# A change to a kernel

A Trainium2 kernel in raw Bass. Each change is traced through the code before it is run; then its result is given, and at the end why.

## The reference

~~~python
import numpy as np
import jax
import jax.numpy as jnp
def _softmax(x, axis=-1):
    return jax.nn.softmax(x, axis=axis)
def _gelu(x):
    return jax.nn.gelu(x, approximate=True)
def _silu(x):
    return jax.nn.silu(x)
def _sigmoid(x):
    return jax.nn.sigmoid(x)
def _layernorm(x, axis=-1, eps=1e-05):
    m = jnp.mean(x, axis=axis, keepdims=True)
    v = jnp.var(x, axis=axis, keepdims=True)
    return (x - m) / jnp.sqrt(v + eps)
def _scatter_add(tgt, idx, src, axis=0):
    return tgt.at[idx].add(src)
def _segment_sum(src, seg, n):
    return jax.ops.segment_sum(src, seg, n)
kernel_name = 'mk_adj_preln_d2_adj_r2_2010b6'
def setup_inputs(seed: int=0):
    np.random.seed(seed)
    _w = jnp.asarray
    def _rec_inputs():
        import jax
        import jax.numpy as jnp
        _gk = jax.random.key(seed)
        x = -0.000929 + 1 * jax.random.normal(jax.random.fold_in(_gk, 1), (8192, 64), jnp.float32)
        _a = jax.random.bernoulli(jax.random.fold_in(_gk, 2), 0.000244141, (8192, 8192))
        _a = jnp.logical_or(_a, jnp.swapaxes(_a, -1, -2))
        _a = jnp.logical_or(_a, jnp.eye(8192, dtype=bool))
        _af = _a.astype(jnp.float32)
        _af = _af * jax.random.uniform(jax.random.fold_in(_gk, 3), (8192, 8192), jnp.float32, 0.05, 1)
        adj = _af
        return (x, adj)
    x, adj = _rec_inputs()
    def _L0_gnn_setup():
        import jax, jax.numpy as jnp
        import numpy as np
        P_DROP = 0.1
        key = jax.random.key(seed)
        k1, k2, k3 = jax.random.split(key, 3)
        N, D = (8192, 64)
        x = jax.random.normal(k1, (N, D), dtype=jnp.float32)
        adj = jax.random.uniform(k2, (N, N), dtype=jnp.float32)
        u = jax.random.uniform(k3, (N, D), dtype=jnp.float32)
        return {'x': x, 'adj': adj, 'u': u}
    _L0_gnn_all = _L0_gnn_setup()
    _L0_gnn_in = {k: v for k, v in _L0_gnn_all.items() if k in ('u',)}
    del _L0_gnn_all
    def _L1_gnn_setup():
        import jax, jax.numpy as jnp
        import numpy as np
        N = 8192
        F_IN = 64
        F_OUT = 64
        key = jax.random.key(seed)
        k1, k2, k3 = jax.random.split(key, 3)
        inp = jax.random.normal(k1, (N, F_IN), dtype=jnp.float32)
        adj = jax.random.uniform(k2, (N, N), dtype=jnp.float32)
        limit = np.sqrt(6.0 / (F_IN + F_OUT)).astype(np.float32)
        W = jax.random.uniform(k3, (F_IN, F_OUT), dtype=jnp.float32, minval=-limit, maxval=limit)
        b = jnp.zeros((F_OUT,), dtype=jnp.float32)
        return {'input': inp, 'adj': adj, 'W': W, 'b': b}
    _L1_gnn_all = _L1_gnn_setup()
    _L1_gnn_in = {k: v for k, v in _L1_gnn_all.items() if k in ('W', 'b')}
    del _L1_gnn_all
    return {'x': x, 'adj': adj, 'L0_gnn_u': _L0_gnn_in['u'], 'L1_gnn_W': _L1_gnn_in['W'], 'L1_gnn_b': _L1_gnn_in['b']}
def reference(x, adj, L0_gnn_u, L1_gnn_W, L1_gnn_b):
    import jax
    import jax.numpy as jnp
    def _L0_gnn_ref(x, adj, u):
        import jax, jax.numpy as jnp
        import numpy as np
        P_DROP = 0.1
        keep = (u >= P_DROP).astype(x.dtype)
        x_drop = x * keep / (1.0 - P_DROP)
        return jnp.matmul(adj, x_drop)
    def _L1_gnn_ref(input, adj, W, b):
        import jax, jax.numpy as jnp
        import numpy as np
        N = 8192
        F_IN = 64
        F_OUT = 64
        h = input @ W
        out = adj @ h + b
        return out
    h = jnp.maximum(_layernorm(x, axis=-1), 0.0)
    x = x + _L0_gnn_ref(h, adj, L0_gnn_u)
    h = jnp.maximum(_layernorm(x, axis=-1), 0.0)
    x = x + _L1_gnn_ref(h, adj, L1_gnn_W, L1_gnn_b)
    return x
_drawn_inputs = setup_inputs
def setup_inputs(seed=0):
    import zlib
    import numpy as np
    out = dict(_drawn_inputs(seed))
    spreads = {'L1_gnn_b': (0.0, 0.1)}
    factors = {}
    for name, (base, spread) in spreads.items():
        noise = np.random.default_rng([zlib.crc32(name.encode()), seed]).standard_normal(out[name].shape)
        drawn = base * np.exp(spread * noise) if base else spread * noise
        out[name] = jnp.asarray(drawn.astype(out[name].dtype))
    for name, factor in factors.items():
        out[name] = (out[name] * factor).astype(out[name].dtype)
    return out
~~~

## The kernel

This version passes the check below. Parts that the changes do not touch are left out, as marked.

~~~python
import concourse.bass as bass
from concourse import mybir
from contextlib import ExitStack
P = 128
N = 8192
D = 64
BLK = 512
BLOCKS = N // BLK
TILES = BLK // P
HALVES = 2
HALF_BLK = BLK // HALVES
# ... lines 12 to 24 stand in the diff
BOTH_NODES = 2
TERMS = [(1, BOTH_NODES, A11_B11, True), (1, 1, S2_T2, True), (1, 1, S3_T3, True),
         (2, BOTH_NODES, A11_B11, True), (2, BOTH_NODES, S1_T1, True), (2, BOTH_NODES, S2_T2, True),
         (2, BOTH_NODES, S4_B22, False)]
# ... lines 29 to 31 left out
class Load:
    def __init__(self, kind, i, k):
        self.kind, self.i, self.k = kind, i, k
        self.size = 0.5 if kind == "top" and i == 0 else 1.0
        self.first = self.until = None
    def offset(self, i):
        return i % 2 * HALF_TILES * BLK if self.kind == "top" and self.i else 0
class Item:
    def __init__(self, kind, operands, k, row=None, unit=None, tiles=range(TILES)):
        self.kind, self.operands, self.k, self.row, self.unit, self.tiles = kind, operands, k, row, unit, tiles
        self.steps = 2 if kind == "one" else 3.5 if kind == "seven" else len(tiles)
        self.needs = k + 2 if tiles.stop == TILES or k else 1
# ... lines 44 to 186 stand in the diff
        for load in t.loads():
            if load.first is None:
                load.first = n
                loads.append(load)
            load.until = n
    sevens = [t for t in items if t.kind == "seven"]
    loads.sort(key=lambda load: load.first - (SEVEN_LOAD if items[load.first].kind == "seven" else 0))
    free, holder, count = [-1] * SLOTS, [None] * SLOTS, [0] * SLOTS
    for n, load in enumerate(loads):
        load.slot = min(range(SLOTS), key=lambda q: free[q])
        assert free[load.slot] < min(later.first for later in loads[n:]), "a block needs a slot that is still held"
        count[load.slot] += 1
        load.before, load.arrived = holder[load.slot], 16 * count[load.slot]
        holder[load.slot], free[load.slot] = load, load.until
    released = -1
# ... lines 202 to 210 stand in the diff
    for n, t in enumerate(items):
        if t.unit is not None:
            for half in range(2):
                if t.kind in ("one", "seven") or (t.kind == "both" and half != t.row % 2) \
                        or (t.kind == "mix" and half == 1):
                    unit_items[t.unit][half].append(n)
# ... lines 217 to 228 stand in the diff
        elif t.kind == "ahead":
            t.sum = Sum(t.row // 2, t.row % 2, n)
            t.sum.ahead = t.row
            sums.append(t.sum)
        elif t.kind in ("both", "seven"):
            if (t.row, t.kind) not in row_sum:
                row_sum[t.row, t.kind] = Sum(t.row // 2, t.row % 2, n)
                row_sum[t.row, t.kind].seven = t.row if t.kind == "seven" else None
                sums.append(row_sum[t.row, t.kind])
# ... lines 238 to 255 stand in the diff
    q_before = None
# ... lines 257 to 278 stand in the diff
    END = len(items)
    assert sorted(ahead_done) == list(range(1, BLOCKS))
    last = items[-1]
    assert last.kind == "pair" and last.sum.first == last.sum.last == END - 1 and finals[-1] == last.sum.p
# ... lines 283 to 290 left out
    def unit_tiles(m):
        tiles = width(m) // P
        at = tile_of(row_of(m), m * HALF_TILES if m < HALVES else 0)
# ... lines 294 to 296 left out
    with ExitStack() as ctx:
# ... lines 298 to 305 left out
        w_twice = sb("w_twice", [P, D + 1])
        bias = w_twice[:, D:D + 1]
        eps = sb("eps", [P, 2])
        quarters = sb("quarters", [P, QUARTERS, TILES // 2, HALF_BLK])
        mixed = sb("mixed", [P, SEVEN_SETS, 4, TILES // 2, D])
# ... lines 311 to 317 stand in the diff
        row_sums = ctx.enter_context(nc.psum_tensor("row_sums", [P, 2, BLK], f32))
        banks = ctx.enter_context(nc.psum_tensor("banks", [P, SUM_BANKS + SEVEN_BANKS, BLK], f32))
        centred = [banks[:, n, :] for n in range(SUM_BANKS + SEVEN_BANKS)] + [row_sums[:, 1, :]]
        centred = [bank.rearrange("p (t d) -> p t d", d=D) for bank in centred]
        block_arrived = [sem(f"block_arrived{n}") for n in range(SLOTS)]
        x_arrived = [sem(f"x_arrived{n}") for n in range(len(PARTS))]
        u_arrived = [sem(f"u_arrived{n}") for n in range(len(PARTS))]
        weights_arrived = sem("weights_arrived")
# ... lines 326 to 335 left out
        used = sem("used")
# ... lines 337 to 341 left out
        seven_mixed = sem("seven_mixed")
# ... lines 343 to 345 left out
        sum_added = sem("sum_added")
# ... lines 347 to 374 left out
        def _(sp):
            for n, (p0, p1) in enumerate(PARTS):
                t = slice(2 * p0 * TILES, 2 * p1 * TILES)
                sp.dma_start(x1[:, p0:p1, :], x[:, p0:p1, :]).then_inc(x_arrived[n], 16)
                sp.dma_start(u_sb[:, t, :], u[:, t, :]).then_inc(u_arrived[n], 16)
            for load in loads:
                if load.before is not None:
                    sp.wait_ge(used, load.before.until + 1)
# ... lines 383 to 388 left out
                elif load.kind == "top":
                    to, of = blocks[:, slot, :], adj[(2 * i + k) * BLOCKS, :, :]
                elif i == 0:
                    to = blocks[:, slot, :].rearrange("p (h c) -> p h c", h=HALVES)
                    of = adj[0:BLOCKS].rearrange("(h a) p (b c) -> a b p h c", h=HALVES, b=2)[k // 2, k % 2]
                else:
                    to, of = blocks[:, slot, :], adj[i * BLOCKS + k, :, :]
                sp.dma_start(to, of).then_inc(block_arrived[slot], 16)
# ... lines 397 to 400 left out
            for part in range(2):
                sp.wait_ge(finished_taken, PAIRS + part)
                sp.dma_start(out[:, last.sum.p, nodes_of(part)], x1[:, last.sum.p, nodes_of(part)])\
                    .then_inc(stored, 16)
            sp.wait_ge(stored, 16 * (PAIRS + 1))
        @block.gpsimd
# ... lines 407 to 414 stand in the diff
                half = centring[(1 - n) * D:(2 - n) * D, n * D:(n + 1) * D]
                nc.gpsimd.memset(half, -1.0 / D).then_inc(centring_made, 1)
            for n in range(2):
# ... lines 418 to 422 left out
        def _(act):
# ... lines 424 to 426 left out
                    .then_inc(x_squared, 1)
            def deviation_x(p):
                t = pair_tiles(p)
# ... lines 430 to 435 stand in the diff
            for p in range(PAIRS):
                squares_x(p)
                deviation_x(p)
            for m in range(UNITS):
                s = row_of(m)
                tiles = width(m) // P
# ... lines 442 to 449 left out
                if m == 0:
                    act.wait_ge(weights_arrived, 32)
# ... lines 452 to 456 left out
        def _(dve):
            def sum_squares_x(p):
                t = pair_tiles(p)
                dve.wait_ge(x_squared, p + 1)
                nc.vector.tensor_reduce(square[:, t], features[:, t, D:2 * D], AX.X, ALU.add).then_inc(x_summed, 1)
# ... lines 462 to 481 left out
            def unit_of_layer_1(m):
                s, tiles = row_of(m), width(m) // P
                shape = [P, tiles, D]
                mine, sums_of_row = turned[:, 0:tiles, :], x1_of(m)
                mean, var, std = total2[:, 0:tiles], square2[:, 0:tiles], dev2[:, 0:tiles]
                power = row_sums[:, m % 2, 0:tiles * D].rearrange("p (t d) -> p t d", d=D)
                dve.wait_ge(used, max(unit_last[m].values()) + 1)
                if s:
                    dve.wait_ge(sum_added, max(ahead_done[s], seven_done.get(s, 0)))
                for half in unit_last[m]:
                    row_steps[0] += 1
                    found = row_sums[half * D:(half + 1) * D, m % 2, 0:width(m)]
                    nc.vector.tensor_tensor(sums_of_row, sums_of_row, found, ALU.add).then_inc(row_summed, 1)
                    dve.wait_ge(row_summed, row_steps[0])
                if m:
                    dve.wait_ge(row_placed, m * (P // SQ))
                    dve.wait_ge(row_placed_act, m * (P // SQ))
                nc.vector.transpose(row_sums[x1_half(s), m % 2, 0:width(m)], sums_of_row).then_inc(row_turned, 1)
                dve.wait_ge(row_turned, m + 1)
                base = x1_half(s).start
                part = row_sums[base:base + SQ, m % 2, 0:width(m)].rearrange("p (t a f) -> p t a f", t=tiles, f=SQ)
                for a in range(P // SQ):
                    nc.vector.tensor_copy(turned[a * SQ:(a + 1) * SQ, 0:tiles, 0:SQ], part[:, :, a, :])\
                        .then_inc(row_placed, 1)
                dve.wait_ge(row_placed, (m + 1) * (P // SQ))
                dve.wait_ge(row_placed_act, (m + 1) * (P // SQ))
                link2(nc.vector.tensor_reduce(mean, mine, AX.X, ALU.add))
                link2(nc.vector.scalar_tensor_tensor(out=mine, in0=mean.unsqueeze(2).to_broadcast(shape),
                                                     scalar=-1.0 / D, in1=mine, op0=ALU.mult, op1=ALU.add))
                link2(nc.vector.tensor_tensor(power, mine, mine, ALU.mult))
                nc.vector.tensor_reduce(var, power, AX.X, ALU.add).then_inc(h2_summed, 1)
                dve.wait_ge(h2_dev, m + 1)
                link2(nc.vector.reciprocal(var, std))
                nc.vector.scalar_tensor_tensor(
                    out=features[:, unit_tiles(m), D:2 * D], in0=mine, scalar=0.0,
                    in1=var.unsqueeze(2).to_broadcast(shape), op0=ALU.max, op1=ALU.mult)\
                    .then_inc(h2_ready, 1)
            def make_quarters(t):
                a11, a12, a21, a22 = (quarter(t, nodes, tiles) for nodes in range(2) for tiles in range(2))
# ... lines 521 to 534 stand in the diff
                dve.wait_ge(seven_made, 4 * t.nth + 1)
                nc.vector.tensor_tensor(combined(t, 1), combined(t, 0), a11, ALU.subtract).then_inc(seven_made, 1)
            def make_last_quarter(t):
                if t.nth:
                    dve.wait_ge(used, sevens[t.nth - 1].n + 1)
# ... lines 540 to 552 stand in the diff
                    if nodes != BOTH_NODES:
                        to, found = to[:, nodes_of(nodes)], found[:, nodes_of(column)]
                    elif shared:
                        to = to.rearrange("p (h c) -> p h c", h=2)
                        found = found[:, nodes_of(column)].unsqueeze(1).to_broadcast([D, 2, HALF_BLK])
                    nc.vector.tensor_tensor(to, to, found, ALU.add).then_inc(sum_added, 1)
            def add_sum(q):
                at = slice(0, P) if q.half is None else slice(q.half * D, (q.half + 1) * D)
                dve.wait_ge(used, q.last + 1)
                if q.earlier:
                    dve.wait_ge(sum_added, q.earlier)
                else:
                    dve.wait_ge(xd_ready, PAIRS)
                mine = acc[at, q.p, :]
                if q.opens:
                    nc.vector.tensor_copy(mine, banks[at, q.bank, :]).then_inc(sum_added, 1)
                else:
                    nc.vector.tensor_tensor(mine, mine, banks[at, q.bank, :], ALU.add).then_inc(sum_added, 1)
                if q.ahead is not None:
                    at = slice((1 - q.half) * D, (2 - q.half) * D)
                    mine = x1[at, q.p, :]
                    nc.vector.tensor_tensor(mine, mine, banks[at, q.bank, :], ALU.add).then_inc(sum_added, 1)
            def pair_of_rows(p):
# ... lines 576 to 578 left out
                if n == 0:
                    dve.wait_ge(biased, UNITS)
                left, right = x1[:, p, 0:half], x1[:, p, half:BLK]
                nc.vector.tensor_tensor(left, left, bank[:, 0, 0:half], ALU.add).then_inc(rows_ready, 1)
# ... lines 583 to 592 left out
            def add_last(part):
                dve.wait_ge(last_summed, part + 1)
                dve.wait_ge(sum_added, last.sum.earlier + part)
                mine = acc[:, last.sum.p, nodes_of(part)]
                nc.vector.tensor_tensor(mine, mine, banks[:, last_bank(part), nodes_of(part)], ALU.add)\
                    .then_inc(sum_added, 1)
            def last_pair_of_rows(part):
                mine = x1[:, last.sum.p, nodes_of(part)]
                dve.wait_ge(finished_ready, PAIRS + part)
                nc.vector.tensor_tensor(mine, mine, final_banks(PAIRS - 1 + part)[:, 0, 0:BLK // 2], ALU.add)\
# ... lines 603 to 616 stand in the diff
            if END - 2 in final_end:
                pair_of_rows(final_end[END - 2])
            add_last(1)
# ... lines 620 to 622 left out
        def _(pe):
            def arrived(t):
                for load in t.loads():
                    if load.first == t.n:
                        pe.wait_ge(block_arrived[load.slot], load.arrived)
            def pieces(operand, k, j):
                i, loads = operand
                if i:
                    at = loads[0].offset(i) + (j % HALF_TILES if loads[0].kind == "top" else j) * BLK
                    return [(slice(0, BLK), blocks[:, loads[0].slot, at:at + BLK])]
                found = []
                for half in range(HALVES):
                    at = ((half if loads[0].kind == "again" else k % 2) * TILES + j) * HALF_BLK
# ... lines 636 to 639 left out
            def layer_1(t, operand, k, j, half, last):
                at = slice(half * D, (half + 1) * D)
                (nodes, tile), = pieces(operand, k, j)
# ... lines 643 to 649 stand in the diff
                    half, at = j % 2, j * HALF_BLK
                    done = nc.tensor.matmul(row_sums[half * D:(half + 1) * D, t.unit % 2, 0:HALF_BLK],
                                            features[:, tile_of(t.k + j // TILES, j % TILES), 0:D],
# ... lines 653 to 656 left out
            def layer_1_ahead(t, j, half):
                at = slice(half * D, (half + 1) * D)
# ... lines 659 to 661 left out
            def layer_2(t, operand, j, half):
                at = slice(half * D, (half + 1) * D)
# ... lines 664 to 666 left out
                                        stop=t.n == t.sum.last and j == t.tiles[-1])
            def layer_2_of_row_0(t, n):
                for q in (2 * n, 2 * n + 1):
# ... lines 670 to 676 stand in the diff
                b11, b12, b21, b22 = (features_of(t, tiles, layer) for tiles in range(2) for layer in (1, 2))
                t1, t2, t3, t4 = (mixed[:, t.set, n, :, :] for n in range(4))
                opens, closes = t.n == t.sum.first, t.n == t.sum.last
                def product(to, of, by, j, first=False):
                    bank, half, column = to
                    return nc.tensor.matmul(banks[half * D:(half + 1) * D, SUM_BANKS + bank, nodes_of(column)],
                                            by[:, j, :], of[:, j, :], start=opens and first and j == 0,
                                            stop=closes and j == 1, skip_group_check=True)
                def of_layer_1(half, nodes, of, by, j):
                    nc.tensor.matmul(row_sums[half * D:(half + 1) * D, t.unit % 2, nodes_of(nodes)], by[:, j, :],
# ... lines 687 to 693 stand in the diff
                for j in range(2):
                    of_layer_1(j, 0, a12, b21, j)
                pe.wait_ge(seven_made, 4 * t.nth + 2)
# ... lines 697 to 699 left out
                pe.wait_ge(seven_made, 4 * t.nth + 4)
                for j in range(2):
                    product(S2_T2, s2, t2, j)
                    done = product(S4_B22, s4, b22, j)
# ... lines 704 to 709 left out
            def multiply(t):
# ... lines 711 to 715 left out
                if t.sum is not None:
                    pe.wait_ge(h2_ready, t.needs)
                    if t.n == t.sum.first and t.sum.before is not None:
                        pe.wait_ge(sum_added, t.sum.before.done)
# ... lines 720 to 724 left out
                else:
                    for j in t.tiles:
                        if t.kind == "one":
                            done = layer_1(t, t.operands[0], t.k, j, j % 2, j >= TILES - 2)
                        elif t.kind == "both":
                            layer_1(t, t.operands[0], t.k, j, 1 - s % 2, j == TILES - 1)
                            done = layer_2(t, t.operands[0], j, s % 2)
                        elif t.kind == "ahead":
                            layer_1_ahead(t, j, 1 - s % 2)
                            done = layer_2(t, t.operands[0], j, s % 2)
                        elif t.kind == "pair":
                            lower(t, j)
                            done = layer_2(t, t.operands[1], j, 1)
                        else:
                            lower(t, j)
                            done = layer_1(t, t.operands[1], t.k1, j, 1, j == TILES - 1)
                done.then_inc(used, 1)
            def finish(n, r, c, bank, acc_of):
                return nc.tensor.matmul(final_banks(n)[c * D:(c + 1) * D, bank, 0:acc_of.shape[1]],
                                        w_twice[r * D:(r + 1) * D, 0:D], acc_of, start=True, stop=True)
            def finish_pair(p):
# ... lines 746 to 752 stand in the diff
                pe.wait_ge(sum_added, closing[pair_end[p]].done)
                for part in range(2):
                    for r in range(2):
                        done = finish(n, r, 1 - r if part == 0 else r, part,
                                      acc[r * D:(r + 1) * D, p, nodes_of(part)])
                done.then_inc(finished_ready, 1)
            def multiply_last(part):
                if part == 0:
                    pe.wait_ge(h2_ready, last.needs)
                    pe.wait_ge(sum_added, last.sum.before.done)
                    arrived(last)
                else:
                    pe.wait_ge(sum_added, last.sum.earlier)
# ... lines 766 to 775 left out
                done.then_inc(last_summed, 1)
            def finish_last(part):
                pe.wait_ge(rows_ready, 2 * (PAIRS - 2 + part))
                pe.wait_ge(finished_taken, PAIRS - 2 + part)
                pe.wait_ge(sum_added, last.sum.earlier + 1 + part)
                for r in range(2):
                    done = finish(PAIRS - 1 + part, r, 1 - r, 0, acc[r * D:(r + 1) * D, last.sum.p, nodes_of(part)])
                done.then_inc(finished_ready, 1)
            pe.wait_ge(centring_made, 5)
            for p in range(PAIRS):
# ... lines 786 to 791 left out
                done.then_inc(x_centred, 1)
# ... lines 793 to 802 left out
def kernel(x, adj, L0_gnn_u, L1_gnn_W, L1_gnn_b):
# ... lines 804 to 809 left out
    left = blocks[0].reshape(PAIRS, 2, P, TILES, HALVES, HALF_BLK).transpose(4, 0, 2, 1, 3, 5)
    top = blocks[2:, 0].reshape(PAIRS - 1, 2, P, HALVES, HALF_TILES, BLK).transpose(0, 3, 2, 1, 4, 5)
    blocks = np.ascontiguousarray(blocks).reshape(BLOCKS, BLOCKS, P, TILES * BLK)
    blocks[0] = left.reshape(BLOCKS, P, TILES * BLK)
    blocks[2:, 0] = top.reshape(BLOCKS - 2, P, TILES * BLK)
    blocks = blocks.reshape(BLOCKS * BLOCKS, P, TILES * BLK)
    by_feature = np.asarray(x).reshape(PAIRS, 2, BLK, D)[:, ::-1].transpose(1, 3, 0, 2)
# ... lines 817 to 823 stand in the diff
    bass_gnn(nc, *args, out)
    r = run_bass_kernel_spmd(nc, [{f"in_{name}": a for name, a in arrays.items()}], core_ids=[0])
    rows = r.results[0]["out"].reshape(2, D, PAIRS, BLK)[::-1]
    return np.ascontiguousarray(rows.transpose(2, 0, 3, 1)).reshape(N, D)
~~~

## The check

Each version is built for the chip and then run in the instruction-level simulator with its race detector on. The run must end, and the outputs must be finite and agree with the reference within bounds. A version can fail by a data race, a semaphore race, a deadlock, NaN or inf, wrong values, a read of memory that it has not written, or a refusal by the build. The simulator fills memory that was never written with NaN and refuses most reads of bytes that still belong to an earlier tile.

## Change 1, to the kernel above

~~~diff
--- before.py
+++ after.py
@@ -12,13 +12,28 @@
 HALF_TILES = TILES // HALVES
 UNITS = BLOCKS + 1
 PAIRS = BLOCKS // 2
-KEPT = 2
-SLOTS = 16
-AHEAD_ROWS, AHEAD_TO = 2, BLOCKS
-SEVEN_FROM = 4
-SEVEN_LOAD, SEVEN_MADE, SEVEN_SETS, QUARTERS, SEVENS = 2, 3, 2, 5, 12
+SLOTS = 18
+SEVEN_LOAD, SEVEN_MADE, SEVEN_SETS, QUARTERS = 2, 3, 2, 5
 SUM_BANKS, SEVEN_BANKS = 4, 2
-STEP, BLOCK_LOAD, LANDING, MARGIN, H2_LEAD, SEVEN_OFF, LATE_OFF = 0.858, 2.49, 1.6, 8.0, 8.0, (12.0, 8.0), (14.0, 30.0)
+ORDER = """
+h0 h2 h4 h6 h8 h10 h12 h14 i6 i8 i10 i12 t1 t2 t3 t4 t5 t6 t7 t8 t9 t10 t11 t12 t13 t14 t15 i14 i4 i2 i0 o1.6
+o1.7 o1.8 o1.9 o1.10 m0.5 u1 u2 u3 u4 u5 u6 u7 u8 u9 u10 u11 u12 u13 u14 u15 o1.11 o1.12 o1.13 o1.14 o1.15
+o1.4 o1.3 o1.2 o1.1 o2.6 o2.7 o2.8 o2.9 p0.1 b2.1 a3.1 a4.1 a5.1 a6.1 a7.1 o2.10 a8.1 o2.11 a9.1 o2.12 a10.1
+o2.13 o2.14 a11.1 o2.15 a12.1 o2.5 a13.1 o2.4 a14.1 o2.3 a15.1 o2.2 o3.7 o3.8 o3.9 o3.10 o3.11 o3.12 m2.6 b3.2
+p0.2 o3.13 a10.2 o3.14 a11.2 o3.15 a12.2 o3.5 o3.4 o3.3 o4.8 a13.2 o4.9 o4.10 a14.2 o4.11 o4.12 a15.2 o4.13
+s4.3 p2.3 p0.3 o4.14 s4.2 o4.15 o4.7 o4.6 o4.5 o4.4 o5.9 o5.10 o5.11 o5.12 o5.13 o5.14 m4.8 s5.4 p2.4 p0.4
+s5.2 o5.15 s5.3 o5.7 o5.6 o5.5 o6.10 o6.11 o6.12 o6.13 o6.14 o6.15 s6.5 p4.5 p2.5 s6.2 s6.3 o6.9 s6.4 o6.8
+o6.7 o6.6 o7.11 o7.12 o7.13 o7.14 r0.5 m6.10 s7.6 p4.6 s7.2 s7.3 o7.15 s7.4 o7.9 s7.5 o7.8 o7.7 o8.12 o8.13
+o8.14 o8.15 r2.6 s8.7 p6.7 p4.7 s8.2 s8.3 s8.4 o8.11 s8.5 o8.10 s8.6 o8.9 o8.8 o9.13 o9.14 r0.6 o9.15 o9.11
+m8.12 s9.8 s9.2 p6.8 s9.3 s9.4 s9.5 s9.6 r2.7 o9.10 s9.7 o9.9 o10.14 r0.7 o10.15 o10.13 r4.8 s10.9 p8.9 s10.3
+p6.9 s10.4 s10.5 o10.12 s10.6 s10.7 o10.11 s10.8 r2.8 o10.10 o11.15 r0.8 o11.13 r4.9 m10.14 s11.10 s11.3 p8.10
+s11.4 s11.5 s11.6 o11.12 r2.9 s11.7 s11.8 s11.9 o11.11 r0.9 o12.15 r6.10 o12.14 r4.10 s12.11 s12.3 p10.11
+s12.4 p8.11 s12.5 s12.6 s12.7 o12.13 r2.10 s12.8 s12.9 s12.10 o12.12 r0.10 r6.11 o13.14 r4.11 r2.11 m12.15
+s13.3 s13.12 s13.4 p10.12 s13.5 s13.6 s13.7 s13.8 s13.9 o13.13 s13.10 s13.11 r0.11 r8.12 o14.15 r6.12 r4.12
+s14.13 s14.3 p12.13 s14.4 s14.5 p10.13 s14.6 s14.7 s14.8 s14.9 r2.12 s14.10 o14.14 s14.11 s14.12 r0.12 r8.13
+r6.13 r4.13 m14.15 s15.3 s15.4 b15.14 s15.5 s15.6 p12.14 s15.7 s15.8 s15.9 s15.10 r2.13 s15.11 s15.12 s15.13
+r0.13 r10.14 r8.14 r6.14 r4.14 r2.14 r0.14 p14.15 p12.15 r10.15 r8.15 r6.15 r4.15 r2.15 r0.15
+"""
 PARTS = [(0, PAIRS // 2), (PAIRS // 2, PAIRS)]
 PART_OF = [n for n, (p0, p1) in enumerate(PARTS) for _ in range(p0, p1)]
 A11_B11, S2_T2, S1_T1, S4_B22, S3_T3 = (0, 0, 0), (0, 0, 1), (1, 0, 0), (0, 1, 0), (0, 1, 1)
@@ -44,143 +59,48 @@
         self.sum = None
     def loads(self):
         return [load for _, loads in self.operands for load in loads]
+    def sum_needs(self):
+        return None if self.kind == "one" else self.needs
 class Sum:
     def __init__(self, p, half, n):
-        self.p, self.half, self.first, self.ahead, self.seven = p, half, n, None, None
-def stays(i, k):
-    return k <= i // 2 * 2 + 1 + KEPT
-def merged(queues, windows):
-    total = sum(t.steps * STEP for q in queues for t in q)
-    done, now, out = [0] * len(queues), 0.0, []
-    while any(d < len(q) for d, q in zip(done, queues)):
-        best = None
-        for n, q in enumerate(queues):
-            if done[n] == len(q):
-                continue
-            begin, end = windows[n][0], max(total - windows[n][1], windows[n][0] + 1.0)
-            if now < begin and any(d < len(r) and now >= w[0] for d, r, w in zip(done, queues, windows)):
-                continue
-            at = begin + (end - begin) * (done[n] + 0.5) / len(q)
-            if best is None or at < best[0]:
-                best = (at, n)
-        t = queues[best[1]][done[best[1]]]
-        done[best[1]] += 1
-        out.append(t)
-        now += t.steps * STEP
-    return out
-class Order:
-    def __init__(self):
-        self.whole = {}
-        self.left = [[Load("left", half, pair) for pair in range(PAIRS)] for half in range(HALVES)]
-        self.top = [[Load("top", p, half) for p in range(PAIRS)] for half in range(HALVES)]
-        self.waiting = []
-    def operand(self, i, k):
+        self.p, self.half, self.first, self.ahead, self.seven, self.rest_of = p, half, n, None, None, None
+def ordered():
+    whole = {}
+    left = [[Load("left", half, pair) for pair in range(PAIRS)] for half in range(HALVES)]
+    top = [[Load("top", p, half) for p in range(PAIRS)] for half in range(HALVES)]
+    def operand(i, k):
         if i == 0:
-            return i, [self.left[half][k // 2] for half in range(HALVES)]
-        return i, [self.whole.setdefault((i, k), Load("whole", i, k))]
-    def one(self, s, k):
-        return Item("one", [self.operand(s, k)], k, s, s + 1)
-    def both(self, s, k):
-        spread = k * max(0, s - SEVENS) // s != (k + 1) * max(0, s - SEVENS) // s
-        whole = s < SEVEN_FROM or spread or (s, k) == (BLOCKS - 1, BLOCKS - 2)
-        return Item("both" if whole else "seven", [self.operand(s, k)], k, s, s + 1)
-    def layer_1_of(self, s):
-        far = [j for j in range(s, BLOCKS) if not stays(s, j)]
-        near = [j for j in range(s, BLOCKS) if stays(s, j)]
-        return [self.one(s, j) for j in far + near[::-1]]
-    def layer_1_of_half(self, half):
-        near = [pair for pair in range(PAIRS) if stays(0, 2 * pair)]
-        far = [pair for pair in range(PAIRS) if not stays(0, 2 * pair)]
-        return [Item("one", [(0, [self.left[half][pair]])], 2 * pair, 0, half)
-                for pair in (near + far if half == 0 else far + near[::-1])]
-    def layer_2_of(self, k, ones):
-        late = []
-        if k % 2 == 0:
-            other = ones.pop(0)
-            late.append(Item("mix", [self.operand(k, k), other.operands[0]], k, k + 1, k + 2))
-            late[-1].k1 = other.k
-        if 0 < k < BLOCKS - 1:
-            late.append(self.both(k + 1, k))
-        for p in range(PAIRS - 1, -1, -1):
-            if 2 * p + 1 <= k:
-                if stays(2 * p, k):
-                    late.append(Item("pair", [self.operand(2 * p, k), self.operand(2 * p + 1, k)], k))
-                else:
-                    again = [(i, [Load("again", i, k)]) for i in (2 * p, 2 * p + 1)]
-                    self.waiting.append((min(k + 2, BLOCKS), Item("pair", again, k)))
-        return late
-    def first_rows(self):
-        items, kept, more, ready, here = [], [], [], [], set()
-        array = transfer = 0.0
-        self.taken = set()
-        for unit in range(AHEAD_ROWS + HALVES):
-            s = unit - 1
-            if unit < HALVES:
-                own = self.layer_1_of_half(unit)
-            else:
-                ones = self.layer_1_of(s)
-                own = [self.both(s, j) for j in range(1, s - 1) if (s, j) not in self.taken]
-                for t in self.layer_2_of(s - 1, ones):
-                    (kept if all(load in here for load in t.loads()) else more).append(t)
-                own += ones
-            if 1 <= unit <= HALVES:
-                half = unit - 1
-                for i in range(1, BLOCKS):
-                    tiles = range(half * HALF_TILES, (half + 1) * HALF_TILES)
-                    more.append(Item("ahead", [(i, [self.top[half][i // 2]])], 0, i, None, tiles))
-                    self.taken.add((i, 0))
-            if unit > HALVES:
-                for i in range(s + 1, AHEAD_TO):
-                    more.append(Item("ahead", [self.operand(i, s - 1)], s - 1, i))
-            while own or any(t.unit == unit for t in kept + more):
-                kept_now = [t for t in kept if t.needs <= len(ready) and ready[t.needs - 1] <= array]
-                more_now = [t for t in more if ready[t.needs - 1] <= array]
-                if kept_now and (array < transfer + BLOCK_LOAD + LANDING or not (own or more_now)):
-                    t = kept_now[0]
-                elif more_now and (not own or array < transfer + BLOCK_LOAD + LANDING + MARGIN):
-                    t = more_now[0]
-                elif own:
-                    t = own[0]
-                else:
-                    array = min(ready[t.needs - 1] for t in kept + more)
-                    continue
-                for queue in (kept, more, own):
-                    if t in queue:
-                        queue.remove(t)
-                if t.kind == "ahead":
-                    self.taken.add((t.row, t.k))
-                for load in t.loads():
-                    if load not in here:
-                        here.add(load)
-                        transfer += BLOCK_LOAD * load.size
-                        array = max(array, transfer + LANDING)
-                array += t.steps * STEP
-                items.append(t)
-            ready.append(array + H2_LEAD)
-        for t in [t for t in more if t.k == 0 and t.kind == "ahead"]:
-            items.append(t)
-            more.remove(t)
-        return items, kept + [t for t in more if t.kind != "ahead"]
-    def items(self):
-        items, left = self.first_rows()
-        for s in range(AHEAD_ROWS + 1, BLOCKS + 1):
-            ones = self.layer_1_of(s)
-            both = left + [self.both(s, j) for j in range(s - 1) if s < BLOCKS and (s, j) not in self.taken]
-            left = []
-            late = self.layer_2_of(s - 1, ones)
-            again = [t for at, t in self.waiting if at <= s]
-            if s == BLOCKS:
-                items += [t for t in again if t.k < s - 1] + late + [t for t in again if t.k == s - 1]
-            else:
-                work = STEP * sum(t.steps for t in ones + both + late)
-                loads = BLOCK_LOAD * (len(ones) + len(both) + 1)
-                again = again[:max(0, int((0.97 * work - loads) / (2 * BLOCK_LOAD - 4 * STEP * 0.97)))]
-                items += merged([both, ones, again, late], [SEVEN_OFF, (0, 0), (0, 0), LATE_OFF])
-            self.waiting = [w for w in self.waiting if w[1] not in again]
-        assert not self.waiting
-        return items
+            return i, [left[half][k // 2] for half in range(HALVES)]
+        return i, [whole.setdefault((i, k), Load("whole", i, k))]
+    items = []
+    for word in ORDER.split():
+        kind, numbers = word[0], [int(number) for number in word[1:].split(".")]
+        if kind in "hi":
+            k, half = numbers[0], "hi".index(kind)
+            items.append(Item("one", [(0, [left[half][k // 2]])], k, 0, half))
+        elif kind in "tu":
+            i, half = numbers[0], "tu".index(kind)
+            tiles = range(half * HALF_TILES, (half + 1) * HALF_TILES)
+            items.append(Item("ahead", [(i, [top[half][i // 2]])], 0, i, None, tiles))
+        elif kind == "m":
+            k, j = numbers
+            items.append(Item("mix", [operand(k, k), operand(k + 1, j)], k, k + 1, k + 2))
+            items[-1].k1 = j
+        elif kind == "p":
+            i, k = numbers
+            items.append(Item("pair", [operand(i, k), operand(i + 1, k)], k))
+        elif kind == "r":
+            i, k = numbers
+            items.append(Item("pair", [(n, [Load("again", n, k)]) for n in (i, i + 1)], k))
+        elif kind == "a":
+            i, k = numbers
+            items.append(Item("ahead", [operand(i, k)], k, i))
+        else:
+            i, k = numbers
+            items.append(Item({"o": "one", "b": "both", "s": "seven"}[kind], [operand(i, k)], k, i, i + 1))
+    return items
 def plan():
-    items = Order().items()
+    items = ordered()
     loads = []
     for n, t in enumerate(items):
         t.n = n
@@ -202,9 +122,20 @@
     for load in loads:
         released = max(released, load.before.until if load.before else -1)
         load.released = released
+    sets, mixes = [None] * SEVEN_SETS, 0
     for n, t in enumerate(sevens):
-        t.nth, t.set = n, n % SEVEN_SETS
-        t.at = max(t.n - SEVEN_MADE, t.loads()[0].released, sevens[n - SEVEN_SETS].n if n >= SEVEN_SETS else 0)
+        t.nth, t.mixed_after, t.mixes = n, None, True
+        for q in range(SEVEN_SETS):
+            if sets[q] is not None and sets[q].k == t.k:
+                t.set, t.mixes = q, False
+        if t.mixes:
+            t.set = min(range(SEVEN_SETS), key=lambda q: sets[q].n if sets[q] else -1)
+            t.mixed_after = sets[t.set]
+            mixes += 1
+        t.mixed = 4 * mixes if t.mixes else sets[t.set].mixed
+        sets[t.set] = t
+        t.at = max(t.n - SEVEN_MADE, t.loads()[0].released, sevens[n - 2].n if n >= 2 else 0,
+                   t.mixed_after.n if t.mixed_after else 0)
         t.at_last = max(t.at, sevens[n - 1].n if n else 0)
         assert t.at_last < t.n
     unit_items = {m: [[], []] for m in range(UNITS)}
@@ -217,12 +148,24 @@
     unit_first = {m: {half: h[0] for half, h in enumerate(halves) if h} for m, halves in unit_items.items()}
     unit_last = {m: {half: h[-1] for half, h in enumerate(halves) if h} for m, halves in unit_items.items()}
     unit_end = {max(t.n for t in items if t.unit == m): m for m in range(UNITS)}
-    assert all(t.at >= max(n for n, m in unit_end.items() if m < t.unit) + 2 for t in sevens)
-    sums, row_sum = [], {}
+    end_of = {m: n for n, m in unit_end.items()}
+    assert [end_of[m] for m in range(UNITS)] == sorted(end_of.values())
+    for t in items:
+        assert t.unit is None or t.unit < 2 or t.n > end_of[t.unit - 2]
+        assert t.sum_needs() is None or t.n > end_of[t.needs - 1]
+    for t in sevens:
+        t.at, t.at_last = max(t.at, end_of[t.unit - 1]), max(t.at_last, end_of[t.unit - 1])
+        assert t.at_last < t.n
+    sums, row_sum, pair_before = [], {}, None
     for n, t in enumerate(items):
         if t.kind == "pair":
-            t.sum = Sum(t.operands[0][0] // 2, None, n)
-            sums.append(t.sum)
+            p = t.operands[0][0] // 2
+            if pair_before is not None and pair_before.sum.p == p and t.n < len(items) - 1:
+                t.sum = pair_before.sum
+            else:
+                t.sum = Sum(p, None, n)
+                sums.append(t.sum)
+            pair_before = t
         elif t.kind == "mix":
             t.sum = Sum(t.k // 2, 0, n)
             sums.append(t.sum)
@@ -238,18 +181,26 @@
             t.sum = row_sum[t.row, t.kind]
         if t.sum is not None:
             t.sum.last = n
+    rests = []
+    for q in sums:
+        if q.seven is not None:
+            q.rest = Sum(q.p, q.half, q.first)
+            q.rest.rest_of, q.rest.last = q, end_of[q.seven + 1]
+            rests.append(q.rest)
     done, ahead_done, opened, seven_done = 0, {}, set(), {}
-    for q in sorted(sums, key=lambda q: q.last):
+    for q in sorted(sums + rests, key=lambda q: (q.last, q.rest_of is not None)):
         q.earlier = done
         halves = {(q.p, half) for half in ((0, 1) if q.half is None else (q.half,))}
-        assert not halves & opened or halves <= opened
-        q.opens = not halves & opened
-        opened |= halves
-        done += len(TERMS) if q.seven is not None else 1 if q.ahead is None else 2
+        if q.seven is not None:
+            done += sum(layer == 1 for layer, _, _, _ in TERMS)
+            seven_done[q.seven] = done
+        else:
+            assert not halves & opened or halves <= opened
+            q.opens = not halves & opened
+            opened |= halves
+            assert not (q.rest_of and q.opens)
+            done += sum(layer == 2 for layer, _, _, _ in TERMS) if q.rest_of else 1 if q.ahead is None else 2
         q.done = done
-        if q.seven is not None:
-            assert not q.opens
-            seven_done[q.seven] = done
         if q.ahead is not None:
             ahead_done[q.ahead] = done
     bank_free, bank_of = [-1] * (SUM_BANKS + SEVEN_BANKS), [None] * (SUM_BANKS + SEVEN_BANKS)
@@ -257,22 +208,25 @@
     for q in sums:
         if q.seven is not None:
             q.before = q_before or max((r for r in bank_of[SUM_BANKS:] if r), key=lambda r: r.done)
-            q_before = q
+            q_before = q.rest
+            assert q.first > q.before.last
             continue
         q.bank = min(range(SUM_BANKS if q.last >= sevens[0].n else len(bank_free)), key=lambda b: bank_free[b])
         assert bank_free[q.bank] < q.first, "more open sums than banks"
         q.before = bank_of[q.bank]
         bank_free[q.bank], bank_of[q.bank] = q.last, q
     pair_end = {}
-    for q in sums:
+    for q in sums + rests:
         pair_end[q.p] = max(pair_end.get(q.p, -1), q.last)
     finals = sorted(range(PAIRS), key=lambda p: pair_end[p])
-    return items, loads, sums, sevens, ahead_done, seven_done, unit_first, unit_last, unit_end, pair_end, finals
+    rests_at = {q.last: q for q in rests}
+    return (items, loads, sums, sevens, ahead_done, seven_done, unit_first, unit_last, unit_end, pair_end, finals,
+            rests_at)
 def bass_gnn(nc, x, adj, u, wb, out):
     f32 = mybir.dt.float32
     ALU, ACT, AX = mybir.AluOpType, mybir.ActivationFunctionType, mybir.AxisListType
     (items, loads, sums, sevens, ahead_done, seven_done, unit_first, unit_last, unit_end, pair_end,
-     finals) = plan()
+     finals, rests_at) = plan()
     closing = {q.last: q for q in sums}
     final_of = {p: n for n, p in enumerate(finals)}
     final_end = {pair_end[p]: p for p in finals}
@@ -311,7 +265,7 @@
         total2 = sb("total2", [P, TILES])
         square2 = sb("square2", [P, TILES])
         dev2 = sb("dev2", [P, TILES])
-        turned = mixed[:, 0, 0:2, :, :].rearrange("p n t d -> p (n t) d")
+        turned = quarters[:, 0, :, :].rearrange("p t (h d) -> p (t h) d", d=D)[:, 0:TILES, :]
         centring = mixed[:, 1, 0, :, :].rearrange("p t d -> p (t d)")
         square, dev = mixed[:, 1, 1, 0, :], mixed[:, 1, 1, 1, :]
         u_sb = acc[:, :, :].rearrange("p a (t d) -> p (a t) d", d=D)
@@ -407,8 +361,6 @@
         def _(pool):
             nc.gpsimd.memset(eps[:, 0:1], EPS).then_inc(cleared, 1)
             nc.gpsimd.memset(eps[:, 1:2], (1.0 - DROP) ** 2 * EPS).then_inc(cleared, 1)
-            pool.dma_start(w_twice[0:D, :], wb).then_inc(weights_arrived, 16)
-            pool.dma_start(w_twice[D:P, :], wb).then_inc(weights_arrived, 16)
             nc.gpsimd.memset(centring[:, :], 0.0).then_inc(centring_made, 1)
             pool.wait_ge(centring_made, 1)
             for n in range(2):
@@ -430,6 +382,8 @@
                 act.wait_ge(x_summed, p + 1)
                 nc.scalar.activation(dev[:, t], square[:, t], ACT.Sqrt, bias=eps[:, 1:2],
                                      scale=(1.0 - DROP) ** 2 / D).then_inc(x_dev, 1)
+            act.dma_start(w_twice[0:D, :], wb).then_inc(weights_arrived, 16)
+            act.dma_start(w_twice[D:P, :], wb).then_inc(weights_arrived, 16)
             act.wait_ge(cleared, 2)
             nc.scalar.activation(dev[:, 0:1], eps[:, 0:1], ACT.Sqrt).then_inc(warm, 1)
             act.wait_ge(warm, 1)
@@ -521,14 +475,17 @@
                 b11, b12, b21, b22 = (features_of(t, tiles, layer) for tiles in range(2) for layer in (1, 2))
                 t1, t2, t3, t4 = (mixed[:, t.set, n, :, :] for n in range(4))
                 dve.wait_ge(h2_ready, t.unit)
-                if t.nth >= SEVEN_SETS:
-                    dve.wait_ge(used, sevens[t.nth - SEVEN_SETS].n + 1)
-                nc.vector.tensor_tensor(t1, b12, b11, ALU.subtract).then_inc(seven_mixed, 1)
-                nc.vector.tensor_tensor(t3, b22, b12, ALU.subtract).then_inc(seven_mixed, 1)
-                dve.wait_ge(seven_mixed, 4 * t.nth + 1)
-                nc.vector.tensor_tensor(t2, b22, t1, ALU.subtract).then_inc(seven_mixed, 1)
-                dve.wait_ge(seven_mixed, 4 * t.nth + 3)
-                nc.vector.tensor_tensor(t4, b21, t2, ALU.subtract).then_inc(seven_mixed, 1)
+                if t.nth >= 2:
+                    dve.wait_ge(used, sevens[t.nth - 2].n + 1)
+                if t.mixes:
+                    if t.mixed_after is not None:
+                        dve.wait_ge(used, t.mixed_after.n + 1)
+                    nc.vector.tensor_tensor(t1, b12, b11, ALU.subtract).then_inc(seven_mixed, 1)
+                    nc.vector.tensor_tensor(t3, b22, b12, ALU.subtract).then_inc(seven_mixed, 1)
+                    dve.wait_ge(seven_mixed, t.mixed - 3)
+                    nc.vector.tensor_tensor(t2, b22, t1, ALU.subtract).then_inc(seven_mixed, 1)
+                    dve.wait_ge(seven_mixed, t.mixed - 1)
+                    nc.vector.tensor_tensor(t4, b21, t2, ALU.subtract).then_inc(seven_mixed, 1)
                 dve.wait_ge(block_arrived[t.loads()[0].slot], t.loads()[0].arrived)
                 nc.vector.tensor_tensor(combined(t, 0), a21, a22, ALU.add).then_inc(seven_made, 1)
                 nc.vector.tensor_tensor(a21, a11, a21, ALU.subtract).then_inc(seven_made, 1)
@@ -540,13 +497,11 @@
                 dve.wait_ge(seven_made, 4 * t.nth + 3)
                 nc.vector.tensor_tensor(combined(t, 2), quarter(t, 0, 1), combined(t, 1), ALU.subtract)\
                     .then_inc(seven_made, 1)
-            def add_seven(q):
+            def add_seven(q, of):
                 dve.wait_ge(used, q.last + 1)
-                for n, (layer, nodes, (bank, half, column), shared) in enumerate(TERMS):
-                    if n == 0:
-                        dve.wait_ge(sum_added, q.earlier)
-                    elif TERMS[n - 1][0] == layer:
-                        dve.wait_ge(sum_added, q.earlier + n)
+                terms = [term for term in TERMS if (term[0] == 2) == (of is not q)]
+                for n, (layer, nodes, (bank, half, column), shared) in enumerate(terms):
+                    dve.wait_ge(sum_added, of.earlier + n)
                     at = q.half if layer == 2 else 1 - q.half
                     to = (acc if layer == 2 else x1)[at * D:(at + 1) * D, q.p, :]
                     found = banks[half * D:(half + 1) * D, SUM_BANKS + bank, :]
@@ -603,14 +558,19 @@
                     .then_inc(finished_taken, 1)
             for n in range(END - 1):
                 if n in closing:
-                    (add_sum if closing[n].seven is None else add_seven)(closing[n])
+                    if closing[n].seven is None:
+                        add_sum(closing[n])
+                    else:
+                        add_seven(closing[n], closing[n])
+                if n in unit_end:
+                    unit_of_layer_1(unit_end[n])
+                if n in rests_at:
+                    add_seven(rests_at[n].rest_of, rests_at[n])
                 for t in sevens:
                     if t.at == n:
                         make_quarters(t)
                     if t.at_last == n:
                         make_last_quarter(t)
-                if n - 1 in unit_end:
-                    unit_of_layer_1(unit_end[n - 1])
                 if n - 1 in final_end:
                     pair_of_rows(final_end[n - 1])
             add_last(0)
@@ -643,7 +603,7 @@
                 start, started[t.unit, half] = not started[t.unit, half], True
                 return nc.tensor.matmul(row_sums[at, t.unit % 2, nodes], features[:, tile_of(k, j), 0:D], tile,
                                         start=start, stop=last and t.n == unit_last[t.unit][half],
-                                        skip_group_check=t.row >= SEVEN_FROM)
+                                        skip_group_check=True)
             def layer_1_of_half_row(t):
                 load = t.operands[0][1][0]
                 for j in range(2 * TILES):
@@ -670,7 +630,8 @@
                     part, j = divmod(q, TILES)
                     nodes, tile = pieces(t.operands[0], t.k, j)[part]
                     nc.tensor.matmul(banks[0:D, t.sum.bank, nodes], features[:, tile_of(t.k, j), D:2 * D], tile,
-                                     start=j == 0, stop=j == TILES - 1)
+                                     start=t.n == t.sum.first and q == 0,
+                                     stop=t.n == t.sum.last and j == TILES - 1, skip_group_check=True)
             def seven(t):
                 a11, a12, s3, a22 = (quarter(t, nodes, tiles) for nodes in range(2) for tiles in range(2))
                 s1, s2, s4 = (combined(t, n) for n in range(3))
@@ -687,7 +648,7 @@
                                      of[:, j, :], start=not started[t.unit, half], stop=t.n == unit_last[t.unit][half],
                                      skip_group_check=True)
                     started[t.unit, half] = True
-                pe.wait_ge(seven_mixed, 4 * t.nth + 4)
+                pe.wait_ge(seven_mixed, t.mixed)
                 for j in range(2):
                     product(A11_B11, a11, b11, j, first=True)
                     of_layer_1(1, 1, a22, t4, j)
@@ -746,7 +707,7 @@
                 n = final_of[p]
                 if n == 0:
                     pe.wait_ge(weights_arrived, 32)
-                    pe.wait_ge(sum_added, max(seven_done.values()))
+                    pe.wait_ge(sum_added, max(q.done for q in rests_at.values()))
                 if n >= 2:
                     pe.wait_ge(rows_ready, 2 * (n - 1))
                     pe.wait_ge(finished_taken, n - 1)
@@ -817,7 +778,7 @@
     wb = np.concatenate([np.asarray(L1_gnn_W), np.asarray(L1_gnn_b)[:, None]], axis=1)
     arrays = {"x": np.ascontiguousarray(by_feature).reshape(P, PAIRS, BLK), "adj": blocks,
               "u": by_partition(L0_gnn_u).reshape(P, N // P, D), "wb": np.ascontiguousarray(wb)}
-    nc = bacc.Bacc("TRN2", target_bir_lowering=False, num_devices=1)
+    nc = bacc.Bacc("TRN2", target_bir_lowering=False, num_devices=1, dynamic_dma_scratch_size=1024)
     args = [nc.dram_tensor(f"in_{name}", a.shape, mybir.dt.from_np(a.dtype), kind="ExternalInput").ap()
             for name, a in arrays.items()]
     out = nc.dram_tensor("out", (P, PAIRS, BLK), mybir.dt.float32, kind="ExternalOutput").ap()
~~~

### Trace

1. The diff in order.
- Constants: `SLOTS` 16 to 18; the scheduler's tuning values go; a literal `ORDER` arrives.
- `Order` becomes `ordered()`; `sum_needs` and `rest_of` are added.
- `plan()`, sevens: mixed sets are reused by column k (`t.mixes`, `t.mixed_after`, `t.mixed`), and `t.at` changes.
- `plan()`, sums: order asserts; consecutive pairs of one p share a Sum; each seven sum splits into layer 1 and a `rest` for layer 2.
- `turned` moves from `mixed` set 0 to `quarters[:, 0]`.
- The two weight DMAs move from Pool to Activation.
- DVE: conditional mixing, `add_seven(q, of)`, and the unit runs at n instead of n + 1.
- PE: `skip_group_check`, start/stop of row 0, the waits on `seven_mixed` and on the rests' `done`.
- Builder: `dynamic_dma_scratch_size=1024`.

2. Does SBUF still fit? A slot holds 4*512*4 = 8192 bytes per partition, so blocks take 18*8192 = 147456. Features (64 tiles of 128 fp32) take 32768; x1 and acc 16384 each; quarters 5*2*256*4 = 10240; mixed 4096; w_twice 260; eps 8; three small tiles 48. The sum is 227644. The Trainium skill's SBUF page gives 224 KiB = 229376; less 1024 of scratch leaves about 228,200, a margin of about 550. With 16 slots the same sum is 211260 against about 212,800. The declarations in the omitted lines are inferred from their uses. Tight, but it fits.

3. Does the small scratch starve a DMA? It serves descriptors generated by Pool, and both printed `pool.dma_start` lines are removed. The new ones are `act.dma_start(w_twice[0:D, :], wb)` and its twin, each adding 16; the consumers wait for `weights_arrived, 32`, the full total. Plain DMAs from Activation are legal by the skill's DMA page.

4. `turned`: `quarters[:, 0]` is [P, 2, 256], rearranged to 8 by 64, and 0:4 is taken: [P, 4, 64], as `mixed[:, 0, 0:2]` gave before. Can a unit overwrite a quarter that PE still reads? Unit m first waits `used, max(unit_last[m].values()) + 1`, and every seven of unit m is in `unit_items` for both halves. Can a seven of unit m + 1 write before unit m has finished? `t.at` is raised to `end_of[t.unit - 1]`, the loop runs the unit before `make_quarters` at the same n, and `make_quarters` waits `h2_ready, t.unit`. Both directions are ordered.

5. Sets. First trip: s4.3 takes set 0, mixes, `mixed` = 4. s4.2 takes set 1, `mixed` = 8. s5.4 is new and takes set 0 (smallest n), `mixed_after` = s4.3, `mixed` = 12. s5.2 finds k = 2 in set 1, no mixing, `mixed` = 8. s5.3 takes set 0 after s5.4, `mixed` = 16. The inner waits for s5.3 are 13 after t1 (12 + 1) and 15 after t2, which match `t.mixed - 3` and `t.mixed - 1`. Overwriting waits `used, t.mixed_after.n + 1`, where `sets` records the latest user.

6. If the omitted `combined` indexes quarters by `t.set`, can two neighbours collide? A new column takes the older set; a match with the immediately preceding column would break the alternation. The row joins are s4.2/s5.4, s8.6/s9.8, s12.10/s13.3, s13.11/s14.13 and s14.12/s15.3, with no repeat. So `t.set` still alternates like n % 2, and either indexing agrees with `used, sevens[t.nth - 2].n + 1`.

7. Could `seven_made` go out of order? `mixed_after.n` is at most sevens[n-2].n, so `t.at` is monotone. The next seven's `at` is at least the current `at_last`, and in one loop turn `make_last_quarter(t)` precedes the next `make_quarters`. Counts 4*nth + 1 to 4*nth + 4 hold.

8. Seven sums. Three layer-1 terms and four layer-2 terms. `add_seven(q, q)` waits `of.earlier + n` and adds 3; the rest adds 4. The sort key `(q.last, q.rest_of is not None)` matches the loop: closing sum, unit, rest. The unit of row s waits for `seven_done[s]`, now only the layer-1 total, which is what x1 needs; the rest writes acc. The next row's products wait for `t.sum.before.done`, and before is the rest, so banks 4 and 5 are not overwritten during DVE's read. The assert `q.first > q.before.last` excludes the cycle.

9. Can the earlier unit deadlock? At n it waits for used at most n + 1, for sums already closed, and for counts that Activation and DVE itself raise. PE's item needs a unit whose end is strictly before it (new assert). Samples: t1 follows h14; m2.6 follows o2.2; s4.3 follows o3.3; s13.12 follows o12.12; unit 16 ends at s15.13. SP's wait is covered by `loads[0].released` in `t.at`. The PE wait in front of row_sums reuse is in an omitted line, but the assert on `t.unit - 2` agrees with two banks. No cycle shows.

10. `ORDER` coverage. Row 1 layer 1 has 5 from m0.5 and the other columns from o, with t/u for column 0. Row 13 has a13.1, a13.2 and sevens 3 to 12. Row 15 has a15.1, a15.2, sevens 3 to 13 and b15.14. Row 0 pairs run p0.1 to p0.4 and r0.5 to r0.15. No column is missing in these rows.

11. Shared pairs. Going through the pair words, only p0.1 and p0.2 are consecutive with equal p. Row 0 starts at p0.1, q = 0, clearing the bank's bits over quadrants 0 and 1. At q = 4 the other 256 columns have clear bits and are overwritten; p0.2 has no start and accumulates. This is the skill's PSUM rule for `first_mm`. Row 1 lies in quadrants 2 and 3. Its `stop` already uses `t.sum.last`; its start is in an omitted line, but before the change many-item "both" sums passed through the same `layer_2`.

12. Ends: could `closing[pair_end[p]]` miss a key owned by a rest? Rows 14 and 15 have their rests no later than s15.13, and p14.15 follows; other pairs also end with a k = 15 item. PE's first finish waits for the maximum rest total, all closed by then, before the banks can be taken over.

13. Forecast. Nothing met fails on the printed lines. The riskiest access is the reuse of `quarters[:, 0]` as `turned`, closed by the `used` wait of the unit and by `t.at` at least `end_of[t.unit - 1]`. Remaining risk: the space margin of about 550 bytes and the plan's slot and bank asserts, which are not fully evaluated here. The version is expected to pass.

Verdict before the run: it passes the check (chance of passing: 84 in 100).

### Result

The version passed the check. It also gave the right result on a Trainium2 chip.

## Why change 1 passed

A near version gave wrong values:

~~~text
output 0 (8192, 64): relative error 2.173e-02 (under 2e-2 is asked for); farthest at (56, 45): 2.839603900909424 for 5.664850234985352
~~~

From that version to this one:

~~~diff
--- before.py
+++ after.py
@@ -631,5 +631,6 @@
                     nodes, tile = pieces(t.operands[0], t.k, j)[part]
                     nc.tensor.matmul(banks[0:D, t.sum.bank, nodes], features[:, tile_of(t.k, j), D:2 * D], tile,
-                                     start=j == 0, stop=j == TILES - 1)
+                                     start=t.n == t.sum.first and q == 0,
+                                     stop=t.n == t.sum.last and j == TILES - 1, skip_group_check=True)
             def seven(t):
                 a11, a12, s3, a22 = (quarter(t, nodes, tiles) for nodes in range(2) for tiles in range(2))
~~~

The fourth changed hunk lets consecutive "pair" items of one p share a Sum: `t.sum = pair_before.sum`. In `ORDER`, taken through its "p" and "r" words, that happens once: p0.1, then p0.2, with no pair item between. Both add row block 0 into the same `banks[0:D, t.sum.bank, ...]`.

The Trainium skill's PSUM page decides the case: a `first_mm` matmul clears the written bits of the whole 2 KiB bank on the quadrants it writes, and it overwrites, as does a later write wherever the bits are still clear. With `start=j==0`, p0.2 starts again at q = 0 and q = 4, so both 256-column halves overwrite p0.1's partial sum, with no hardware error.

`start=t.n == t.sum.first and q == 0` leaves one start, at p0.1; at q = 4 the bits of the other columns are still clear, so that write overwrites, and p0.2 adds.

The near version's message fits: the farthest element, (56, 45), lies in rows 0 to 511, with 2.8396 for 5.6649. That the loss is column block 1's term is likely; the message does not name the pair. Before the change each pair had its own `Sum(t.operands[0][0] // 2, None, n)`, so `start=j==0` was safe: the second start, at q = 4, came only after the first half's sum was complete.

The trace in hindsight. The forecast was right. Step 11 decided it: it found the sole shared pair Sum and followed the bits through q = 0, q = 4 and p0.2.

Step 6 is false in "The row joins are s4.2/s5.4, s8.6/s9.8, s12.10/s13.3, s13.11/s14.13 and s14.12/s15.3". Rows 4 to 15 give 11 joins; s5.3/s6.5, s6.4/s7.6, s7.5/s8.7, s9.7/s10.9, s10.8/s11.10 and s11.9/s12.11 are missing. None repeats a column, so the alternation stands.

Steps 2, 6, 9 and 11 lean partly on left-out lines: declarations, indexing, a PE wait and the start in `layer_2`. The pass settles the build's space fit and the plan's asserts for this `ORDER`; the chip run gave the right result as well.

To carry over. When a change lets several work items share one PSUM accumulation, check every matmul's start flag against the first item of the shared sum, remembering that a start clears the bits of the whole bank on the quadrants written.
